# Moving the second first-layer normalisation of the routed FFN from the Vector engine to the Scalar engine, and reordering the last gate's normalisation loop

A Trainium2 kernel in raw Bass, reviewed for correctness before it was run.

## The reference

~~~python
import numpy as np
import jax
import jax.numpy as jnp
def _softmax(x, axis=-1):
    return jax.nn.softmax(x, axis=axis)
def _gelu(x):
    return jax.nn.gelu(x, approximate=True)
def _silu(x):
    return jax.nn.silu(x)
def _sigmoid(x):
    return jax.nn.sigmoid(x)
def _layernorm(x, axis=-1, eps=1e-05):
    m = jnp.mean(x, axis=axis, keepdims=True)
    v = jnp.var(x, axis=axis, keepdims=True)
    return (x - m) / jnp.sqrt(v + eps)
def _scatter_add(tgt, idx, src, axis=0):
    return tgt.at[idx].add(src)
def _segment_sum(src, seg, n):
    return jax.ops.segment_sum(src, seg, n)
kernel_name = 'mk_gnn_ffn_d2_gnn_r16_70a71f'
def setup_inputs(seed: int=0):
    np.random.seed(seed)
    _w = jnp.asarray
    def _rec_inputs():
        import jax
        import jax.numpy as jnp
        _gk = jax.random.key(seed)
        x = -0.0003713 + 1 * jax.random.normal(jax.random.fold_in(_gk, 1), (6250, 256), jnp.float32)
        src = jax.random.randint(jax.random.fold_in(_gk, 2), (100000,), 0, 6250, jnp.int32)
        dst = jnp.minimum((6250 * jax.random.uniform(jax.random.fold_in(_gk, 3), (100000,)) ** 2.0).astype(jnp.int32), 99999)
        _o = jnp.argsort(dst, stable=True)
        src = src[_o]
        dst = dst[_o]
        edge_attr_64 = 0.000189758 + 1.00013 * jax.random.normal(jax.random.fold_in(_gk, 12), (100000, 64), jnp.float32)
        return (x, src, dst, edge_attr_64)
    x, src, dst, edge_attr_64 = _rec_inputs()
    def _L0_gnn_setup():
        import jax, jax.numpy as jnp
        import numpy as np
        N_NODES = 3125
        N_EDGES = 50000
        NODE_IN = 256
        EDGE_OUT = 64
        GLOBAL_IN = 128
        NODE_OUT = 256
        HIDDEN = 512
        N_GRAPHS = 64
        key = jax.random.key(seed)
        ks = jax.random.split(key, 8)
        x = jax.random.normal(ks[0], (N_NODES, NODE_IN), dtype=jnp.float32)
        edge_index = jax.random.randint(ks[1], (2, N_EDGES), 0, N_NODES, dtype=jnp.int64)
        edge_attr = jax.random.normal(ks[2], (N_EDGES, EDGE_OUT), dtype=jnp.float32)
        u = jax.random.normal(ks[3], (N_GRAPHS, GLOBAL_IN), dtype=jnp.float32)
        batch = jnp.sort(jax.random.randint(ks[4], (N_NODES,), 0, N_GRAPHS, dtype=jnp.int64))
        in_dim = NODE_IN + EDGE_OUT + GLOBAL_IN
        b1s = 1.0 / np.sqrt(in_dim)
        b2s = 1.0 / np.sqrt(HIDDEN)
        W1 = jax.random.uniform(ks[5], (in_dim, HIDDEN), dtype=jnp.float32, minval=-b1s, maxval=b1s)
        b1 = jnp.zeros((HIDDEN,), dtype=jnp.float32)
        W2 = jax.random.uniform(ks[6], (HIDDEN, NODE_OUT), dtype=jnp.float32, minval=-b2s, maxval=b2s)
        b2 = jnp.zeros((NODE_OUT,), dtype=jnp.float32)
        return {'x': x, 'edge_index': edge_index, 'edge_attr': edge_attr, 'u': u, 'batch': batch, 'W1': W1, 'b1': b1, 'W2': W2, 'b2': b2}
    _L0_gnn_all = _L0_gnn_setup()
    _L0_gnn_in = {k: v for k, v in _L0_gnn_all.items() if k in ('u', 'W1', 'b1', 'W2', 'b2')}
    del _L0_gnn_all
    def _L0_ffn_setup():
        import math
        import jax, jax.numpy as jnp
        import numpy as np
        CAPACITY_FACTOR = 1.25
        TOP_K = 2
        LN_EPS = 1e-05
        def _layer_norm(x, gamma, beta):
            mu = jnp.mean(x, axis=-1, keepdims=True)
            var = jnp.var(x, axis=-1, keepdims=True)
            return (x - mu) * jax.lax.rsqrt(var + LN_EPS) * gamma + beta
        key = jax.random.key(seed)
        ks = jax.random.split(key, 4)
        B, S, D, F, E = (8, 256, 256, 512, 8)
        x = jax.random.normal(ks[0], (B, S, D), dtype=jnp.float32)
        Wr = jax.random.normal(ks[1], (D, E), dtype=jnp.float32) / np.sqrt(D)
        br = jnp.zeros((E,), jnp.float32)
        W1 = jax.random.normal(ks[2], (E, D, F), dtype=jnp.float32) / np.sqrt(D)
        b1 = jnp.zeros((E, F), jnp.float32)
        W2 = jax.random.normal(ks[3], (E, F, D), dtype=jnp.float32) / np.sqrt(F)
        b2 = jnp.zeros((E, D), jnp.float32)
        gamma = jnp.ones((D,), jnp.float32)
        beta = jnp.zeros((D,), jnp.float32)
        return {'x': x, 'Wr': Wr, 'br': br, 'W1': W1, 'b1': b1, 'W2': W2, 'b2': b2, 'gamma': gamma, 'beta': beta}
    _L0_ffn_all = _L0_ffn_setup()
    _L0_ffn_in = {k: v for k, v in _L0_ffn_all.items() if k in ('Wr', 'br', 'W1', 'b1', 'W2', 'b2', 'gamma', 'beta')}
    del _L0_ffn_all
    def _L1_gnn_setup():
        import jax, jax.numpy as jnp
        import numpy as np
        N_NODES = 3125
        key = jax.random.key(seed)
        k1, k2, k3 = jax.random.split(key, 3)
        x = jax.random.normal(k1, (N_NODES, 256), dtype=jnp.float32)
        W = jax.random.normal(k2, (256, 256), dtype=jnp.float32) * (1.0 / np.sqrt(256))
        edge_index = jax.random.randint(k3, (2, 100000), 0, N_NODES, dtype=jnp.int64)
        return {'x': x, 'W': W, 'edge_index': edge_index}
    _L1_gnn_all = _L1_gnn_setup()
    _L1_gnn_in = {k: v for k, v in _L1_gnn_all.items() if k in ('W',)}
    del _L1_gnn_all
    def _L1_ffn_setup():
        import math
        import jax, jax.numpy as jnp
        import numpy as np
        CAPACITY_FACTOR = 1.25
        key = jax.random.key(seed)
        ks = jax.random.split(key, 5)
        B, L, D, F, E = (8, 512, 256, 1024, 8)
        h = jax.random.normal(ks[0], (B, L, D), dtype=jnp.float32)
        gate_w = jax.random.normal(ks[1], (D, E), dtype=jnp.float32) * 0.02
        gate_b = jnp.zeros((E,), dtype=jnp.float32)
        w1 = jax.random.normal(ks[2], (E, D, F), dtype=jnp.float32) * (1.0 / math.sqrt(D))
        b1 = jnp.zeros((E, F), dtype=jnp.float32)
        w2 = jax.random.normal(ks[3], (E, F, D), dtype=jnp.float32) * (1.0 / math.sqrt(F))
        b2 = jnp.zeros((E, D), dtype=jnp.float32)
        return {'h': h, 'gate_w': gate_w, 'gate_b': gate_b, 'w1': w1, 'b1': b1, 'w2': w2, 'b2': b2}
    _L1_ffn_all = _L1_ffn_setup()
    _L1_ffn_in = {k: v for k, v in _L1_ffn_all.items() if k in ('gate_w', 'gate_b', 'w1', 'b1', 'w2', 'b2')}
    del _L1_ffn_all
    return {'x': x, 'src': src, 'dst': dst, 'edge_attr_64': edge_attr_64, 'L0_gnn_u': _L0_gnn_in['u'], 'L0_gnn_W1': _L0_gnn_in['W1'], 'L0_gnn_b1': _L0_gnn_in['b1'], 'L0_gnn_W2': _L0_gnn_in['W2'], 'L0_gnn_b2': _L0_gnn_in['b2'], 'L0_ffn_Wr': _L0_ffn_in['Wr'], 'L0_ffn_br': _L0_ffn_in['br'], 'L0_ffn_W1': _L0_ffn_in['W1'], 'L0_ffn_b1': _L0_ffn_in['b1'], 'L0_ffn_W2': _L0_ffn_in['W2'], 'L0_ffn_b2': _L0_ffn_in['b2'], 'L0_ffn_gamma': _L0_ffn_in['gamma'], 'L0_ffn_beta': _L0_ffn_in['beta'], 'L1_gnn_W': _L1_gnn_in['W'], 'L1_ffn_gate_w': _L1_ffn_in['gate_w'], 'L1_ffn_gate_b': _L1_ffn_in['gate_b'], 'L1_ffn_w1': _L1_ffn_in['w1'], 'L1_ffn_b1': _L1_ffn_in['b1'], 'L1_ffn_w2': _L1_ffn_in['w2'], 'L1_ffn_b2': _L1_ffn_in['b2']}
def reference(x, src, dst, edge_attr_64, L0_gnn_u, L0_gnn_W1, L0_gnn_b1, L0_gnn_W2, L0_gnn_b2, L0_ffn_Wr, L0_ffn_br, L0_ffn_W1, L0_ffn_b1, L0_ffn_W2, L0_ffn_b2, L0_ffn_gamma, L0_ffn_beta, L1_gnn_W, L1_ffn_gate_w, L1_ffn_gate_b, L1_ffn_w1, L1_ffn_b1, L1_ffn_w2, L1_ffn_b2):
    import jax
    import jax.numpy as jnp
    def _L0_gnn_ref(x, edge_index, edge_attr, u, batch, W1, b1, W2, b2):
        import jax, jax.numpy as jnp
        import numpy as np
        N_NODES = 3125
        N_EDGES = 50000
        NODE_IN = 256
        EDGE_OUT = 64
        GLOBAL_IN = 128
        NODE_OUT = 256
        HIDDEN = 512
        N_GRAPHS = 64
        n = x.shape[0]
        src = edge_index[0]
        sums = jax.ops.segment_sum(edge_attr, src, num_segments=n)
        counts = jax.ops.segment_sum(jnp.ones((edge_attr.shape[0],), edge_attr.dtype), src, num_segments=n)
        edge_attr_agg = sums / jnp.maximum(counts, 1.0)[:, None]
        u_expanded = u[batch]
        combined = jnp.concatenate([x, edge_attr_agg, u_expanded], axis=1)
        h = jax.nn.relu(combined @ W1 + b1)
        return h @ W2 + b2
    def _L0_ffn_ref(x, Wr, br, W1, b1, W2, b2, gamma, beta):
        import math
        import jax, jax.numpy as jnp
        import numpy as np
        CAPACITY_FACTOR = 1.25
        TOP_K = 2
        LN_EPS = 1e-05
        def _layer_norm(x, gamma, beta):
            mu = jnp.mean(x, axis=-1, keepdims=True)
            var = jnp.var(x, axis=-1, keepdims=True)
            return (x - mu) * jax.lax.rsqrt(var + LN_EPS) * gamma + beta
        B, S, D = x.shape
        E = Wr.shape[1]
        N = B * S
        K = TOP_K
        logits = jnp.mean(x, axis=1) @ Wr + br
        routing_weights = jax.nn.softmax(logits, axis=-1)
        capacity = float(math.ceil(N * CAPACITY_FACTOR / E))
        expected_loads = routing_weights.sum(axis=0) * (N / B)
        scale = jnp.where(expected_loads > capacity, capacity / expected_loads, 1.0)
        routing_weights = jax.nn.softmax(routing_weights * scale, axis=-1)
        rw_tok = jnp.broadcast_to(routing_weights[:, None, :], (B, S, E)).reshape(N, E)
        top_w, top_i = jax.lax.top_k(rw_tok, K)
        top_w = jax.nn.softmax(top_w, axis=-1)
        xf = x.reshape(N, D)
        h = jax.nn.gelu(jnp.einsum('nd,edf->enf', xf, W1) + b1[:, None, :], approximate=False)
        y = jnp.einsum('enf,efd->end', h, W2) + b2[:, None, :]
        w_dense = jnp.zeros((N, E), x.dtype).at[jnp.arange(N)[:, None], top_i].add(top_w)
        out = jnp.einsum('ne,end->nd', w_dense, y).reshape(B, S, D)
        out = _layer_norm(out + x, gamma, beta)
        return out
    def _L1_gnn_ref(x, W, edge_index):
        import jax, jax.numpy as jnp
        import numpy as np
        N_NODES = 3125
        N = x.shape[0]
        src, dst = (edge_index[0], edge_index[1])
        h = x @ W
        deg = jax.ops.segment_sum(jnp.ones_like(dst, dtype=h.dtype), dst, num_segments=N)
        deg_inv_sqrt = jnp.where(deg > 0, jax.lax.rsqrt(jnp.maximum(deg, 1)), 0.0)
        norm = deg_inv_sqrt[src] * deg_inv_sqrt[dst]
        msgs = h[src] * norm[:, None]
        out = jax.ops.segment_sum(msgs, dst, num_segments=N)
        return out
    def _L1_ffn_ref(h, gate_w, gate_b, w1, b1, w2, b2):
        import math
        import jax, jax.numpy as jnp
        import numpy as np
        CAPACITY_FACTOR = 1.25
        B, L, D = h.shape
        E = gate_w.shape[1]
        T = B * L
        C = max(1, math.ceil(CAPACITY_FACTOR * T / E))
        x = h.reshape(T, D)
        logits = x @ gate_w + gate_b
        probs = jax.nn.softmax(logits, axis=-1)
        idx = jnp.argmax(probs, axis=-1)
        prb = jnp.take_along_axis(probs, idx[:, None], axis=1)[:, 0]
        one_hot = jax.nn.one_hot(idx, E, dtype=jnp.float32)
        pos = (jnp.cumsum(one_hot, axis=0) * one_hot).sum(-1).astype(jnp.int32) - 1
        kept = pos < C
        pos_safe = jnp.where(kept, pos, C)
        buf = jnp.zeros((E, C, D), dtype=h.dtype).at[idx, pos_safe].set(x, mode='drop')
        hmid = jax.nn.relu(jnp.einsum('ecd,edf->ecf', buf, w1) + b1[:, None, :])
        ybuf = jnp.einsum('ecf,efd->ecd', hmid, w2) + b2[:, None, :]
        pos_g = jnp.minimum(pos, C - 1)
        y_tok = ybuf[idx, pos_g] * (prb * kept)[:, None]
        y = y_tok.reshape(B, L, D)
        y = jnp.nan_to_num(y, nan=0.0, posinf=10000.0, neginf=-10000.0)
        return y
    edge_index = jnp.stack([src, dst])
    batch0 = jnp.zeros((6250,), jnp.int32)
    x = x + _L0_gnn_ref(_layernorm(x, axis=-1), edge_index, edge_attr_64, L0_gnn_u, batch0, L0_gnn_W1, L0_gnn_b1, L0_gnn_W2, L0_gnn_b2)
    x = x + _L0_ffn_ref(_layernorm(x, axis=-1)[None], L0_ffn_Wr, L0_ffn_br, L0_ffn_W1, L0_ffn_b1, L0_ffn_W2, L0_ffn_b2, L0_ffn_gamma, L0_ffn_beta)[0]
    x = x + _L1_gnn_ref(_layernorm(x, axis=-1), L1_gnn_W, edge_index)
    x = x + _L1_ffn_ref(_layernorm(x, axis=-1)[None], L1_ffn_gate_w, L1_ffn_gate_b, L1_ffn_w1, L1_ffn_b1, L1_ffn_w2, L1_ffn_b2)[0]
    return x
_drawn_inputs = setup_inputs
def setup_inputs(seed=0):
    import zlib
    import numpy as np
    out = dict(_drawn_inputs(seed))
    spreads = {'L0_gnn_b1': (0.0, 0.1),
     'L0_gnn_b2': (0.0, 0.1),
     'L0_ffn_br': (0.0, 0.8),
     'L0_ffn_b1': (0.0, 0.306),
     'L0_ffn_b2': (0.0, 0.1),
     'L0_ffn_gamma': (1.0, 0.2),
     'L0_ffn_beta': (0.0, 0.1),
     'L1_ffn_gate_b': (0.0, 0.1),
     'L1_ffn_b1': (0.0, 0.8),
     'L1_ffn_b2': (0.0, 0.8)}
    factors = {}
    for name, (base, spread) in spreads.items():
        noise = np.random.default_rng([zlib.crc32(name.encode()), seed]).standard_normal(out[name].shape)
        drawn = base * np.exp(spread * noise) if base else spread * noise
        out[name] = jnp.asarray(drawn.astype(out[name].dtype))
    for name, factor in factors.items():
        out[name] = (out[name] * factor).astype(out[name].dtype)
    return out
~~~

## The kernel before

This version passed the check below.

Parts that the change does not touch are left out, as marked.

~~~python
import concourse.bass as bass
from concourse import mybir
from contextlib import ExitStack
NODES, EDGES, D, DE, DG = 6250, 100000, 256, 64, 128
P = 125
T, ET = NODES // P, EDGES // P
GT = 2
G, N = T // GT, GT * P
EB = 10
B = ET // EB
K = 5
HID0, HID1, HID2 = 512, 512, 1024
E, CAP = 8, 977
SLOTS = 1000
ST = SLOTS // P
HB = B // 2
CB = (4, 12, 8, 8, 8, 20, 12, 8)
CFIRST = tuple(sum(CB[:c]) for c in range(len(CB)))
CLAST = tuple(CFIRST[c] + CB[c] - 1 for c in range(len(CB)))
GA = 14
BR = 128
TB = -(-NODES // BR)
CG = tuple(-(-((EB * P * n + TB * (BR - 1)) // BR) // GA) for n in CB)
GFIRST = tuple(sum(CG[:c]) for c in range(len(CB)))
NGA = sum(CG)
CW = DE + 1
RW = CW + 2
PB = 7
ND = 5
DB = CFIRST[ND]
CAPS = (2, 3, 2, 2, 2)
RANGES = ((288, (0, 1), 0), (352, (2,), 0), (464, (3,), 0), (304, (4,), 0), (304, (4,), 304))
SPAN = (288, 288, 352, 464, 608)
FIRST_OF = (0, 0, 2, 3, 4)
KT = GA * sum(CG)
KD = GA * sum(CG[:ND]) + max(CAPS)
FARM = 131072.0
WN = 96
HB0 = 2 * DB
NHB = 2 * B - HB0
NB = NODES + 128
MADD = tuple((r, c) for r in range(len(RANGES)) for c in RANGES[r][1])
WP = GA // 2
NV = 4
NS = 4
FAR = 65536.0
ROOT_AT = 20
XH_AT = 22
A2_AT = 42
WEIGHTS_AT = 21
ZHALF = 7
CT = ET // G
ZSEM = (0, 1, 2, 2, 3, 3, 4, 4)
HW = EB // 2
MEAN, RSTD, PROB = range(D, D + 3)
XW = D + 3
EPS = 1e-5
FMAX = 3.4028234663852886e38
# ... lines 59 to 89 left out
def build(nc, a, out):
    f32, f32r, bf16, i32, u32 = mybir.dt.float32, mybir.dt.float32r, mybir.dt.bfloat16, mybir.dt.int32, mybir.dt.uint32
    ALU, ACT, AX = mybir.AluOpType, mybir.ActivationFunctionType, mybir.AxisListType.X
    ctx = ExitStack()
    with ctx:
        def sb(name, shape, dt=f32):
            return ctx.enter_context(nc.sbuf_tensor(name, shape, dt))
        def sem(name):
            return ctx.enter_context(nc.semaphore(name))
# ... lines 99 to 102 left out
        def dram(name, rows, cols):
            return nc.dram_tensor(name, (rows, cols), f32, kind="Internal").ap()
        sorted_rows = [dram(f"sorted{c}", CG[c] * GA * BR, RW) for c in range(len(CB))]
        node_sum = [dram(f"node_sum{k}", NODES + P, D) for k in range(K)]
        hid_x = nc.dram_tensor("hid_x", (G, 128, 4 * N), f32, kind="Internal").ap()
# ... lines 108 to 111 left out
        sorted_ends = nc.dram_tensor("sorted_ends", (BR, 2, KD), f32, kind="Internal").ap()
# ... lines 113 to 122 left out
        xTg = area("xTg", [128, 2, 2, N])
        yb = sb("yb", [P, 2, GT, D])
        wk_area = sb("wk", [P, 2 * GT * D])
        wk = wk_area[:, :].rearrange("p (s t d) -> p s t d", s=2, t=GT)
        ends = area("ends", [128, 2 * 8 * N])
        KEPT = 3 * ET
# ... lines 129 to 155 left out
        mv2 = sb("mv2", [P, 2, GT, 2])
        var2 = sb("var2", [P, 2, GT])
        rstd2 = sb("rstd2", [P, 2, GT])
        stat5 = sb("stat5", [P, 5, 6])
        mv5 = sb("mv5", [P, 5, 2])
        mv1 = sb("mv1", [P, T, 2])
        rstd1 = sb("rstd1", [P, T])
        cnt = sb("cnt", [P, T])
        deg = sb("deg", [P, T])
        has = sb("has", [P, T])
        dis = sb("dis", [P, T])
        biasA = sb("biasA", [128, 4])
        b1A = sb("b1A", [128, 4])
        u0 = sb("u0", [DG, 1])
        b2A = sb("b2A", [P, D])
        msum = sb("msum", [128, 2, G])
        mean = sb("mean", [128, 2])
        wr = sb("wr", [128, 2, E])
        rt = sb("rt", [1, 16, E])
        rt_id = sb("rt_id", [1, E], u32)
        wcol = sb("wcol", [128, 2])
        bB1 = sb("bB1", [128, 8])
        b2B = b2A
        gamma = sb("gamma", [P, D])
        beta = sb("beta", [P, D])
        wG = sb("wG", [128, 2, D])
        gw = sb("gw", [128, 2, E])
        gb = sb("gb", [P, E])
        b1E = sb("b1E", [128, 2, 8])
        b2E = sb("b2E", [P, 2, D])
        ps = ctx.enter_context(nc.psum_tensor("ps", [128, 8, 512], f32))
        lo_near, hi_near, one_near = ps[:, 7, 256:256 + BR], ps[0:P, 7, 256 + BR:256 + BR + T], ps[0:P, 7, 256 + BR + T:257 + BR + T]
        def cut(area, rows, at, size):
            return area[0:rows, at:at + size], at + size
        rowb, o = cut(big, P, 0, 2 * EB * P)
        S, o = cut(big, P, o, 2 * EB * P)
        SL, o = cut(big, P, o, EB * P)
        SL = SL.rearrange("p (t q) -> p t q", t=EB)
        rowb = rowb.bitcast(i32).rearrange("p (s t q) -> p s t q", s=2, t=EB)
        S = S.rearrange("p (s t q) -> p s t q", s=2, t=EB)
        bk_count = big[0:P, 0:EB * max(CB) * TB]
        pos = big[0:P, 12000:12000 + ET]
        bk_hot = mid[0:P, 0:EB * max(CB) * TB // 2].bitcast(bf16)
        src_i = xTg[0:P, :, :, :].rearrange("p a c n -> p (a c n)")[:, 0:ET].bitcast(i32)
        src_hi = big[0:P, 11000:11000 + EB * max(CB)]
        src_lo = hT[0:P, 1, 4:8, :].rearrange("p m n -> p (m n)")[:, 0:ET]
        z = hT[:, 0, 4:8, :].rearrange("p m n -> p (m n)")
# ... lines 203 to 217 left out
        va = [area_.rearrange("p (t d) -> p t d", t=EB) for area_ in (
            yb[:, :, :, :].rearrange("p s t d -> p (s t d)")[:, 0:EB * RW], wk_area[0:P, 0:EB * RW],
            xh[:, :, :, :].rearrange("p s t d -> p (s t d)")[:, 0:EB * RW], mid[0:P, 9386:9386 + EB * RW])]
        to_row = [idx_a[:, 0, :], idx_a[:, 1, :], idx_b[:, 0, :], idx_b[:, 1, :]]
# ... lines 222 to 309 left out
        XE = -(-2 * ST * XW // 8) * 8
# ... lines 311 to 351 left out
        s_o0, s_o0e = sem("mlp_out_in_psum"), sem("mlp_out_read")
        s_v1, s_r1, s_x1, s_t1, s_t1e = sem("ln1_var"), sem("ln1_rstd"), sem("ln1_rows"), sem("ln1_T_in_psum"), sem("ln1_T_in_sbuf")
        s_router, s_rprod, s_e1, s_e1x = sem("router_mean_ids_rows"), sem("router_products"), sem("router_args"), sem("softmax_exps")
        s_wbc, s_wBhi, s_wBlo = sem("router_w_set"), sem("wB_hi"), sem("wB_lo")
        s_kept, s_back, s_xhi, s_xlo, s_hBhi, s_hBlo = sem("ends_kept"), sem("ends_back"), sem("xn_hi"), sem("xn_lo"), sem("ffn0_hidden_hi"), sem("ffn0_hidden_lo")
        s_hB, s_hBe, s_oB, s_oBe = sem("ffn0_hidden_in_psum"), sem("ffn0_hidden_in_sbuf"), sem("ffn0_out_in_psum"), sem("ffn0_out_read")
        s_vB, s_rB = sem("lnB_var"), sem("lnB_rstd")
        s_v2, s_r2, s_x2, s_t2, s_t2e = sem("ln2_var"), sem("ln2_rstd"), sem("ln2_rows"), sem("ln2_T_in_psum"), sem("ln2_T_in_sbuf")
        s_hm, s_hrow, s_hw = sem("h_in_psum"), sem("h_in_sbuf"), [sem(f"h_written{i}") for i in range(2)]
        s_dsel, s_mmm, s_mcp = sem("msg_select_set"), sem("msg_sums_in_psum"), sem("msg_sums_in_sbuf")
# ... lines 362 to 365 left out
        s_drow = [sem(f"dst_rows_then_tables_in{i}") for i in range(2)]
        s_mt = [sem(f"msg_scattered{k}") for k in range(K)]
        s_v3, s_r3, s_x3, s_x3c, s_t3, s_t3e, s_l3, s_l3e = sem("ln3_var"), sem("ln3_rstd"), sem("ln3_rows"), sem("ln3_rows_kept"), sem("ln3_T_in_psum"), sem("ln3_T_in_sbuf"), sem("gate_in_psum"), sem("gate_in_sbuf")
        s_gate, s_grk = sem("gate_args_probs_onehot_slots"), sem("gate_ranks_then_tokens_in_psum")
        s_rows, s_prob = [sem(f"x3_rows_written{i}") for i in range(2)], sem("probabilities_written")
        s_hot, s_from = sem("slot_onehots_set"), sem("slot_indices_set")
        s_xe, s_wE = [sem(f"slot_rows_in{i}") for i in range(2)], [sem(f"wE_in{i}") for i in range(2)]
        s_t5, s_t5hi, s_t5lo = sem("slots_T_in_psum"), sem("slots_T_hi"), sem("slots_T_lo")
        s_whi, s_wlo, s_h5, s_h5e, s_hhi, s_hlo = sem("wE_hi"), sem("wE_lo"), sem("ffn1_hidden_in_psum"), sem("ffn1_hidden_in_sbuf"), sem("ffn1_hidden_hi"), sem("ffn1_hidden_lo")
        s_o5, s_o5e = sem("ffn1_out_in_psum"), sem("ffn1_out_read")
        s_xn, s_y5, s_base, s_sc = sem("slot_rows_normalised"), sem("results_set"), sem("x3_written"), [sem(f"results_scattered{i}") for i in range(2)]
        s_dsel2, DSEL2 = s_aT, G
        s_adj, ADJ = s_t0, G
        s_adje, ADJE = s_t0e, G
        s_prod, PROD = s_aTe, G
        s_hin, HIN = [s_hxin[0], s_hxin[1], s_hxw], [16 * ((G + 1) // 2), 16 * (G // 2), 16 * G]
        s_radd, RADD = s_x0, G
        s_rel, REL = s_csel, G
        s_accT, ACCT = s_cmm, G
        s_upd, UPD = s_h0, 4 * G
        s_hplo, HPLO = s_h1, 2 * G
        s_endk, ENDK = s_raw, 32
        s_tabs, TABS = s_t1, G
        QN = E * ST // GT
        QE = ST // GT
        HALF = (2, 3, 6, 7)
        HALF0 = (2, 3, 6, 1)
        def chunk_of(b):
            return max(c for c in range(len(CB)) if CFIRST[c] <= b)
        def of_expert(e, es, j):
            return (e, es, j) if j < QE else (e + 1, 1 - es, j - QE)
        def weight_piece(k, w1_, w2_):
            return w1_[:, k, :] if k < 2 else w2_[:, 4 * (k - 2):4 * (k - 1), :]
        block = ctx.enter_context(nc.Block())
        @block.sync
        def _(sp):
            steps = Steps()
            def load_ends(c):
                sp.dma_start(src_i[:, CFIRST[c] * EB:(CLAST[c] + 1) * EB], src_in[c]).then_inc(s_src[min(c, 1)], 16)
                if c < ND:
                    sp.dma_start(dst_i[:, CFIRST[c] * EB:(CLAST[c] + 1) * EB], dst_in[c]).then_inc(s_src[min(c, 1)], 16)
            def load_block(b):
                c, k = chunk_of(b), b % NV
                if b >= NV:
                    sp.wait_ge(s_put[k], 16 * EB * (b // NV))
                i = (b - CFIRST[c]) * EB
                sp.dma_start(va[k][:, :, 0:DE], attr[c][:, i:i + EB, :]).then_inc(s_va[k], 16)
# ... lines 413 to 456 left out
            for k in range(2):
# ... lines 458 to 460 left out
                sp.dma_start(wB2[:, 4 * k:4 * k + 4, :],
                             a["L0_ffn_W2"][bass.ds(e, 1)].rearrange("a (c p) d -> p (a c) d", p=128)).then_inc(s_wB, 16)
                with nc.allow_non_contiguous_dma(reason="a bias as a column"):
                    sp.dma_start(bB1[:, 4 * k:4 * k + 4],
                                 a["L0_ffn_b1"][bass.ds(e, 1)].rearrange("a (c p) -> p (a c)", p=128)).then_inc(s_wB, 16)
# ... lines 466 to 523 left out
            def load_expert(e, s=None):
# ... lines 525 to 533 left out
                sp.dma_start(w2E[:, s], a["L1_ffn_w2"][bass.ds(e, 1)].rearrange("a (c p) d -> p (a c) d", p=128)).then_inc(s_wE[s], 16)
                with nc.allow_non_contiguous_dma(reason="a bias as a column"):
                    sp.dma_start(b1E[:, s], a["L1_ffn_b1"][bass.ds(e, 1)].rearrange("a (c p) -> p (a c)", p=128)).then_inc(s_wE[s], 16)
                sp.dma_start(b2E[:, s], a["L1_ffn_b2"][bass.ds(e, 1)].rearrange("a d -> (a d)").partition_broadcast(P)).then_inc(s_wE[s], 16)
# ... lines 538 to 542 left out
        def _(act):
# ... lines 544 to 582 left out
            for m in range(4):
                i_ = act.activation(biasA[:, m:m + 1], ps[:, 5, m:m + 1], ACT.Identity, bias=b1A[:, m:m + 1])
            i_.then_inc(s_bAset, 1)
            act.wait_ge(s_bAset, 1)
# ... lines 587 to 590 left out
            def hidden_x(g, s):
                for m in range(4):
                    act.wait_ge(s_h0, g * 4 + (m + 1))
                    act.activation(hT[:, s, m, :], ps[:, 5 + m % 2, 0:N], ACT.Identity, bias=biasA[:, m:m + 1]).then_inc(s_hx, 1)
                act.wait_ge(s_hx, g * 4 + 4)
                if g > 0:
# ... lines 597 to 670 left out
            def h_copy(g, s):
                act.wait_ge(s_hm, g + 1)
                if not (isinstance(g, int) and g == 0):
                    for k in range(2):
                        act.wait_ge(s_hw[k], g * 16)
                for t in range(GT):
                    act.activation(h_row[:, t], ps[0:P, 7, t * D:(t + 1) * D], ACT.Copy, scale=dis[:, bass.ds(g * GT + t, 1)])
                    i_ = act.activation(h_part_r[:, t, 0], ps[0:P, 7, t * D:(t + 1) * D], ACT.Copy, scale=dis[:, bass.ds(g * GT + t, 1)])
                i_.then_inc(s_hrow, 1)
            def hidden0(g, s):
                def hi(i):
                    act.wait_ge(s_hBe, g * 4 + (i + 1))
                    act.activation(h_hi[:, s, 2 * i:2 * i + 2, :], h0_whole[:, s, 2 * i:2 * i + 2, :], ACT.Copy).then_inc(s_hBhi, 1)
                if not (isinstance(g, int) and g < 2):
                    act.wait_ge(s_oB, g - 1)
                for i in range(4):
                    act.wait_ge(s_hB, g * 4 + (i + 1))
                    for m in (2 * i, 2 * i + 1):
                        i_ = act.activation(h0_whole[:, s, m, :], ps[:, HALF0[i], m % 2 * N:(m % 2 + 1) * N], ACT.Gelu, bias=bB1[:, m:m + 1])
                    i_.then_inc(s_hBe, 1)
                    if i:
                        hi(i - 1)
                hi(3)
            def ffn0(g, s=None):
                fixed = isinstance(g, int)
                s = g % 2 if s is None else s
                if not (fixed and g < 2):
                    T2_copy(g - 2, s)
                if not (fixed and g == G - 1):
                    hidden0(g + 1, 1 - s)
                if not (fixed and g >= G - 3):
                    x_hi(g + 3, 1 - s)
                if not (fixed and g < 2):
                    h_copy(g - 2, s)
            for k in range(2):
                h = slice(k * HID1, (k + 1) * HID1)
                act.activation(wB1_hi[:, :, h], wB1[:, :, h], ACT.Copy).then_inc(s_wBhi, 1)
            x_hi(0, 0)
            for k in range(2):
                h = slice(4 * k, 4 * k + 4)
                act.activation(wB2_hi[:, h, :], wB2[:, h, :], ACT.Copy, scale=wcol[:, k:k + 1]).then_inc(s_wBhi, 1)
            x_hi(1, 1)
            hidden0(0, 0)
            x_hi(2, 0)
            in_turns(act, steps, ffn0, G, 4, 3, 2)
            for g in (G - 2, G - 1):
                T2_copy(g, g % 2)
                h_copy(g, g % 2)
            def sources(hb, slot, gathers):
                if not (isinstance(hb, int) and hb < 4):
                    act.wait_ge(s_gk[slot], gathers * (16 * HW))
                act.activation(idx4[:, slot, :], src_f[:, bass.ds((HB0 + hb) * HW, HW)], ACT.Copy).then_inc(s_idx, 1)
            def select_nodes(hb, slot):
                if not (isinstance(hb, int) and hb < 4):
                    act.wait_ge(s_pair, hb - 3)
                for i in range(HW):
                    i_ = act.activation(onto[:, slot, i, :], lo_iota[:, 0:WN], ACT.Abs, bias=not_dst[:, bass.ds((HB0 + hb) * HW + i, 1)])
                i_.then_inc(s_offs, 1)
                act.wait_ge(s_offs, hb + 1)
                act.activation(onto[:, slot], onto[:, slot], ACT.Relu, bias=1.0, scale=-1.0).then_inc(s_onto, 1)
            def adjacency_copy(r, q, i):
                w, s = RANGES[r][0], q % 2
                act.wait_ge(s_adj, ADJ + q + 12 * i + 1)
                if not (isinstance(i, int) and q + 12 * i < 2):
                    act.wait_ge(s_prod, PROD + q + 12 * i - 1)
                act.activation(adj[:, s, 0:w], ps[:, 2 + s, 0:w], ACT.Copy).then_inc(s_adje, 1)
            def copy_turn(r, i):
                for m in range(4):
# ... lines 739 to 791 left out
            def hidden5(q, s, es):
# ... lines 793 to 798 left out
                for i in range(4):
# ... lines 800 to 802 left out
                    for m in (2 * i, 2 * i + 1):
                        i_ = act.activation(h_whole[:, m, :], ps[:, HALF[i], m % 2 * N:(m % 2 + 1) * N], ACT.Relu, bias=b1E[:, es, m:m + 1])
                    i_.then_inc(s_h5e, 1)
                    if i:
# ... lines 807 to 830 left out
        def _(pool):
# ... lines 832 to 868 left out
            for c in range(len(CB)):
# ... lines 870 to 873 left out
                elif CFIRST[c] < ROOT_AT <= CLAST[c]:
                    put_blocks(c, CFIRST[c], ROOT_AT)
                    root(s_v0, s_r0, 1, rstd1[:, :], rstd1[:, :])
                    put_blocks(c, ROOT_AT, CLAST[c] + 1)
                else:
# ... lines 879 to 883 left out
            def mlp_roots(g, s=None):
                s = g % 2 if s is None else s
                root(s_v1, s_r1, g + 1, rstd1[:, bass.ds(g * GT, GT)], var2[:, s, :])
            in_turns(pool, steps, mlp_roots, G, 0, 3, 2)
            def hidden0_lo(g, s, quarters):
                for i in quarters:
                    m = slice(2 * i, 2 * i + 2)
                    pool.wait_ge(s_hBhi, g * 4 + (i + 1))
                    nc.gpsimd.tensor_tensor(h0_lo[:, s, m, :], h0_whole[:, s, m, :], h_hi[:, s, m, :].bitcast(f32), ALU.subtract).then_inc(s_hBlo, 1)
            def h_lo_part(g):
                pool.wait_ge(s_hrow, g + 1)
                nc.gpsimd.tensor_tensor(h_part_r[:, :, 1], h_row, h_part_r[:, :, 0].bitcast(f32), ALU.subtract).then_inc(s_hplo, 1)
            def ffn0(g, s=None):
                fixed = isinstance(g, int)
# ... lines 898 to 904 left out
                if not (fixed and g == 0):
                    root(s_v2, s_r2, g, rstd2[:, 1 - s, :], var2[:, 1 - s, :])
                if not (fixed and g < 2):
                    h_lo_part(g - 2)
            hidden0_lo(0, 0, range(4))
            in_turns(pool, steps, ffn0, G, 2, 3, 2)
            root(s_vB, s_rB, G, rstd[:, (G - 1) % 2, :], var[:, (G - 1) % 2, :])
            root(s_v2, s_r2, G, rstd2[:, (G - 1) % 2, :], var2[:, (G - 1) % 2, :])
            h_lo_part(G - 2)
            h_lo_part(G - 1)
# ... lines 915 to 953 left out
            def hidden_lo(q, s):
                if not (isinstance(q, int) and q < 2):
                    pool.wait_ge(s_o5, q - 1)
                for i in range(4):
                    m = slice(2 * i, 2 * i + 2)
                    pool.wait_ge(s_hhi, q * 4 + (i + 1))
                    nc.gpsimd.tensor_tensor(h_lo[:, s, m, :], h_whole[:, m, :], h_hi[:, s, m, :].bitcast(f32), ALU.subtract).then_inc(s_hlo, 1)
            def scatter_results(q, es, j):
                pool.wait_ge(s_y5, q + 1)
                pool.nop(nofuse=True)
                for t in range(GT):
                    nc.gpsimd.indirect_dma_start(out, bass.IndirectOffsetOnAxis(out_idx[:, es, GT * j + t:GT * j + t + 1], 0), yb[:, j % 2, t, :],
                                                 None, bounds_check=NODES - 1, oob_is_err=False).then_inc(s_sc[j % 2], 16)
            def gather_rows(es, j):
# ... lines 968 to 998 left out
        def _(dve):
# ... lines 1000 to 1023 left out
            def positions(c):
# ... lines 1025 to 1043 left out
                for h in range(0, TB, run):
# ... lines 1045 to 1051 left out
                    settle()
                v.tensor_tensor(bk_cnt, bk_ends[:, 1:TB + 1], bk_ends[:, 0:TB], ALU.subtract).then_inc(s_hist, 1)
                dve.wait_ge(s_histp, 3 * c + 1)
                v.tensor_copy(total, ps[0:TB, 4, 0:1]).then_inc(s_dve, st.up())
# ... lines 1056 to 1066 left out
                base = ps[0:P, 5, 64:64 + TB]
                v.scalar_tensor_tensor(base, ps[0:P, 5, 0:TB], -1.0 - FAR, bk_ends[:, 0:TB], ALU.add, ALU.subtract).then_inc(s_dve, st.up())
                v.tensor_copy(starts, ps[0:TB, 4, 8:9]).then_inc(s_dve, st.up())
                settle()
# ... lines 1071 to 1109 left out
            def x_stats(b, s=None):
# ... lines 1111 to 1117 left out
                settle()
                v.tensor_copy(mv1[:, bass.ds(tiles, 5), :], mv5[:, :, :]).then_inc(s_dve, st.up())
                settle()
            dve.wait_ge(s_x, 16 * (T // EB))
            in_turns(dve, st, x_stats, T // 5, 2, 0, 2)
            v.tensor_scalar(rstd1[:, :], mv1[:, :, 1:2].rearrange("p t a -> p (t a)"), EPS, None, ALU.add).then_inc(s_v0, 1)
            for c in range(4, len(CB)):
                positions(c)
# ... lines 1126 to 1145 left out
            v.tensor_tensor(not_dst.rearrange("p (b k) -> p b k", k=HW), ps[0:P, 3, 0:2 * B].unsqueeze(2).to_broadcast([P, 2 * B, HW]),
                            dst_f.rearrange("p (b k) -> p b k", k=HW), ALU.subtract).then_inc(s_dve, st.up())
            settle()
            v.tensor_scalar(hits[0], not_dst, 0.0, None, ALU.is_le).then_inc(s_dve, st.up())
# ... lines 1150 to 1163 left out
            def ln0_rows(g, s=None):
# ... lines 1165 to 1168 left out
                for t in range(GT):
                    n = bass.ds(g * GT + t, 1)
                    i_ = v.tensor_scalar(xg[:, s, t, :], x[:, n, :].rearrange("p a d -> p (a d)"),
                                         mv1[:, n, 0:1].rearrange("p a d -> p (a d)"), rstd1[:, n], ALU.subtract, ALU.mult)
                i_.then_inc(s_x0, 1)
            dve.wait_ge(s_r0, 1)
            in_turns(dve, st, ln0_rows, G, 2, 1, 2)
            dve.wait_ge(s_schp, 2)
            v.tensor_scalar(in_order[:, :], ps[0:1, 4, 16:17], bk_ge[0:1, 250:251], float(EDGES), ALU.subtract, ALU.is_equal).then_inc(s_sched, 1)
            dve.wait_ge(s_cmm, G)
            v.tensor_copy(cnt[:, :], ps[0:P, 2, 0:T]).then_inc(s_dve, st.up())
            settle()
            v.tensor_scalar(has[:, :], cnt[:, :], 0.0, None, ALU.is_gt).then_inc(s_dve, st.up())
            v.tensor_scalar(deg[:, :], cnt[:, :], 1.0, None, ALU.max).then_inc(s_deg, 1)
            def sorted_hot(g, s=None):
                s = g % NS if s is None else s
# ... lines 1185 to 1238 left out
            def ln1_rows(g, s):
# ... lines 1240 to 1242 left out
                for t in range(GT):
                    n = bass.ds(g * GT + t, 1)
                    i_ = v.tensor_scalar(xh[:, s, t, :], x[:, n, :].rearrange("p a d -> p (a d)"),
                                         mv2[:, s, t, 0:1], rstd1[:, n], ALU.subtract, ALU.mult)
                i_.then_inc(s_x1, 1)
            def mlp(g, s=None):
                fixed = isinstance(g, int)
                s = g % 2 if s is None else s
                if not (fixed and g == G - 1):
                    add_hidden(g + 1, 1 - s)
                if not (fixed and g == 0):
                    ln1_rows(g - 1, 1 - s)
                xs = x[:, bass.ds(g * GT, GT), :]
                dve.wait_ge(s_o0, g + 1)
                v.tensor_tensor(yb[:, s], ps[0:P, 4 + s, :].rearrange("p (t d) -> p t d", t=GT),
                                b2A[:, :].unsqueeze(1).to_broadcast([P, GT, D]), ALU.add).then_inc(s_o0e, 1)
                dve.wait_ge(s_o0e, g + 1)
                v.tensor_tensor(xs, xs, yb[:, s], ALU.add).then_inc(s_dve, st.up())
                settle()
                ln_stats(lambda t: x[:, bass.ds(g * GT + t, 1), :].rearrange("p a d -> p (a d)"), s, stat2,
                         mv2, var2, s_v1)
                v.tensor_copy(mv1[:, bass.ds(g * GT, GT), :], mv2[:, s]).then_inc(s_dve, st.up())
            dve.wait_ge(s_cst, 160)
            add_hidden(0, 0)
            in_turns(dve, st, mlp, G, 2, 3, 2)
            ln1_rows(G - 1, (G - 1) % 2)
            dve.wait_ge(s_t1e, G)
            v.tensor_reduce(mean[:, :], msum[:, :, :], AX, ALU.add).then_inc(s_dve, st.up())
            settle()
            v.tensor_scalar(mean[:, :], mean[:, :], 1.0 / NODES, None, ALU.mult).then_inc(s_router, 1)
            dve.wait_ge(s_rprod, 1)
            v.tensor_tensor(rt[:, 1, :], ps[0:1, 6, 0:E], rt[:, 0, :], ALU.add).then_inc(s_dve, st.up())
            settle()
            def less_max(dst, src_, n):
                v.tensor_reduce(rt[:, 9, 6:7], src_, AX, ALU.max).then_inc(s_dve, st.up())
                settle()
                v.tensor_scalar(dst, src_, rt[:, 9, 6:7], None, ALU.subtract).then_inc(s_e1, 1)
                dve.wait_ge(s_e1x, n)
            def over_sum(dst, src_, at):
                v.reciprocal(rt[:, 9, at + 1:at + 2], rt[:, 9, at:at + 1]).then_inc(s_dve, st.up())
                settle()
                v.tensor_scalar(dst, src_, rt[:, 9, at + 1:at + 2], None, ALU.mult).then_inc(s_dve, st.up())
                settle()
            less_max(rt[:, 1, :], rt[:, 1, :], 1)
            over_sum(rt[:, 3, :], rt[:, 2, :], 0)
            v.tensor_scalar(rt[:, 6, :], rt[:, 3, :], float(NODES), None, ALU.mult).then_inc(s_dve, st.up())
            settle()
            v.reciprocal(rt[:, 7, :], rt[:, 6, :]).then_inc(s_dve, st.up())
            settle()
            v.tensor_scalar(rt[:, 8, :], rt[:, 7, :], float(CAP), 1.0, ALU.mult, ALU.min).then_inc(s_dve, st.up())
# ... lines 1293 to 1299 left out
            v.max_index(rt_id[:, :], rt[:, 13, :], rt[:, 12, :]).then_inc(s_router, 1)
            v.tensor_scalar(rt[:, 10, 0:2], rt[:, 13, 0:2], rt[:, 13, 0:1], None, ALU.subtract).then_inc(s_e1, 1)
            dve.wait_ge(s_e1x, 3)
            over_sum(rt[:, 14, 0:2], rt[:, 11, 0:2], 4)
# ... lines 1304 to 1306 left out
            dve.wait_ge(s_rprod, 2)
            v.tensor_copy(b2B[:, :], ps[0:P, 5, 0:D]).then_inc(s_dve, st.up())
            v.tensor_copy(wcol[:, :], ps[:, 4, 0:2]).then_inc(s_wbc, 1)
            dve.wait_ge(s_wbc, 1)
            def x_lo(g, s):
                dve.wait_ge(s_xhi, g + 1)
                v.tensor_tensor(xB_lo[:, s], xnT[:, :, bass.ds(g * N, N)], xB_hi[:, s].bitcast(f32), ALU.subtract).then_inc(s_xlo, 1)
            for k in range(2):
                h = slice(k * HID1, (k + 1) * HID1)
                dve.wait_ge(s_wBhi, k + 1)
                v.tensor_tensor(wB1_lo[:, :, h], wB1[:, :, h], wB1_hi[:, :, h].bitcast(f32), ALU.subtract).then_inc(s_wBlo, 1)
            x_lo(0, 0)
            for k in range(2):
                h = slice(4 * k, 4 * k + 4)
                dve.wait_ge(s_wBhi, k + 3)
                v.scalar_tensor_tensor(wB2_lo[:, h, :], wB2[:, h, :], wcol[:, k:k + 1], wB2_hi[:, h, :].bitcast(f32), ALU.mult, ALU.subtract).then_inc(s_wBlo, 1)
            x_lo(1, 1)
            x_lo(2, 0)
            def ffn0(g, s=None):
                fixed = isinstance(g, int)
                s = g % 2 if s is None else s
                xs = x[:, bass.ds(g * GT, GT), :]
                y, z = yb[:, s], wk[:, 0]
                def wide(r):
                    return r[:, :].unsqueeze(1).to_broadcast([P, GT, D])
                for t in range(GT):
                    v.tensor_scalar(z[:, t, :], x[:, bass.ds(g * GT + t, 1), :].rearrange("p a d -> p (a d)"),
                                    mv1[:, bass.ds(g * GT + t, 1), 0:1].rearrange("p a d -> p (a d)"),
                                    rstd1[:, bass.ds(g * GT + t, 1)], ALU.subtract, ALU.mult).then_inc(s_dve, st.up())
                settle()
                v.tensor_tensor(z, z, wide(b2B), ALU.add).then_inc(s_dve, st.up())
                settle()
                dve.wait_ge(s_oB, g + 1)
                v.tensor_tensor(y, ps[0:P, 4 + s, :].rearrange("p (t d) -> p t d", t=GT), z, ALU.add).then_inc(s_oBe, 1)
                dve.wait_ge(s_oBe, g + 1)
                ln_stats(lambda t: y[:, t, :], s, stat, mv, var, s_vB)
                if not (fixed and g >= G - 3):
                    x_lo(g + 3, 1 - s)
                dve.wait_ge(s_rB, g + 1)
                for t in range(GT):
                    v.tensor_scalar(z[:, t, :], y[:, t, :], mv[:, s, t, 0:1], rstd[:, s, t:t + 1], ALU.subtract, ALU.mult).then_inc(s_dve, st.up())
                settle()
                v.tensor_tensor(z, z, wide(gamma), ALU.mult).then_inc(s_dve, st.up())
                settle()
                v.tensor_tensor(z, z, wide(beta), ALU.add).then_inc(s_dve, st.up())
                settle()
                v.tensor_tensor(xs, xs, z, ALU.add).then_inc(s_dve, st.up())
                settle()
                ln_stats(lambda t: x[:, bass.ds(g * GT + t, 1), :].rearrange("p a d -> p (a d)"), s, stat2,
                         mv2, var2, s_v2)
                dve.wait_ge(s_r2, g + 1)
                if not (fixed and g < 2):
                    dve.wait_ge(s_t2, g - 1)
                for t in range(GT):
                    i_ = v.tensor_scalar(xh[:, s, t, :], x[:, bass.ds(g * GT + t, 1), :].rearrange("p a d -> p (a d)"),
                                         mv2[:, s, t, 0:1], rstd2[:, s, t:t + 1], ALU.subtract, ALU.mult)
                i_.then_inc(s_x2, 1)
            in_turns(dve, st, ffn0, G, 2, 3, 2)
# ... lines 1365 to 1383 left out
            RELS = tuple(TB * sum(len(RANGES[k][1]) for k in range(r)) for r in range(len(RANGES)))
# ... lines 1385 to 1463 left out
            def sum_tables(g, s, turn):
                c = unsorted
                dve.wait_ge(s_drow[s], turn * (16 * K) + 16 * (B // 2))
                for k in range(1, K):
                    o_ = acc[:, bass.ds(g * GT, GT), :] if k == K - 1 else yb[:, s]
                    v.tensor_tensor(o_, tab[:, s, 0] if k == 1 else yb[:, s], tab[:, s, k], ALU.add).then_inc(
                        s_fs if k == K - 1 else c.sem, 1 if k == K - 1 else c.up())
                    if k < K - 1:
# ... lines 1472 to 1479 left out
                dve.wait_ge(s_hrow, G)
                v.memset(hT[:, 0, :, :], 0.0).then_inc(s_branch, 1)
                by_turns(msg_select, (0, B), unsorted)
                by_turns(sum_tables, (0, G - 1), unsorted)
                sum_tables(G - 1, 0, G // 2 + 1)
                dve.wait_ge(s_fs, G)
                in_turns(dve, Steps(), add_rows, G, 2, 1, 2)
            dve.wait_ge(s_upd, UPD + G)
            def ln3_rows(g, s):
                dve.wait_ge(s_r3, g + 1)
                if not (isinstance(g, int) and g < 2):
                    dve.wait_ge(s_t3, g - 1)
                for t in range(GT):
                    i_ = v.tensor_scalar(xh[:, s, t, :], x[:, bass.ds(g * GT + t, 1), :].rearrange("p a d -> p (a d)"),
                                         mv[:, s, t, 0:1], rstd[:, s, t:t + 1], ALU.subtract, ALU.mult)
                i_.then_inc(s_x3, 1)
            def logits(g, s):
                dve.wait_ge(s_l3, g + 1)
                v.tensor_tensor(gate3[:, 0, bass.ds(g * GT, GT), :], ps[0:P, 6 + s, 0:GT * E].rearrange("p (t e) -> p t e", t=GT),
                                gb[:, :].unsqueeze(1).to_broadcast([P, GT, E]), ALU.add).then_inc(s_l3e, 1)
            def gate_group(g, s=None):
                fixed = isinstance(g, int)
                s = g % 2 if s is None else s
                if not (fixed and g < 2):
                    dve.wait_ge(s_x3c, g - 1)
                settle()
                ln_stats(lambda t: x[:, bass.ds(g * GT + t, 1), :].rearrange("p a d -> p (a d)"), s, stat, mv, var, s_v3,
                         None if fixed and g < 3 else lambda: logits(g - 3, 1 - s))
                if not (fixed and g == 0):
                    ln3_rows(g - 1, 1 - s)
            in_turns(dve, st, gate_group, G, 4, 3, 2)
            ln3_rows(G - 1, (G - 1) % 2)
            for g in (G - 3, G - 2, G - 1):
                logits(g, g % 2)
            dve.wait_ge(s_l3e, G)
            def tt(o_, i0, i1, op):
                v.tensor_tensor(o_, i0, i1, op).then_inc(s_dve, st.up())
                settle()
            def ts(o_, i0, c1, c2, op0, op1=ALU.bypass):
                v.tensor_scalar(o_, i0, c1, c2, op0, op1).then_inc(s_dve, st.up())
                settle()
            def red(o_, i_, op):
                v.tensor_reduce(o_, i_, AX, op).then_inc(s_dve, st.up())
                settle()
            def per_token(k):
                return g50[:, k, :].unsqueeze(2).to_broadcast([P, T, E])
            def per_expert(r):
                return r.unsqueeze(1).to_broadcast([P, T, E])
            red(g50[:, 0, :], gate3[:, 0], ALU.max)
            v.tensor_tensor(gate3[:, 1], gate3[:, 0], per_token(0), ALU.subtract).then_inc(s_gate, 1)
            dve.wait_ge(s_e1x, 4)
            red(g50[:, 1, :], gate3[:, 1], ALU.add)
            red(g50[:, 2, :], gate3[:, 1], ALU.max)
# ... lines 1533 to 1547 left out
            settle()
            tt(gate3[:, 9], gate3[:, 9], gate3[:, 7], ALU.subtract)
            tt(gate3[:, 9], gate3[:, 9], gate3[:, 6], ALU.add)
            tt(gate3[:, 9], gate3[:, 9], gate3[:, 5], ALU.mult)
# ... lines 1552 to 1581 left out
            def split_weights(e, es, k):
                piece = weight_piece(k, w1E[:, es], w2E[:, es])
                dve.wait_ge(s_whi, e * 4 + (k + 1))
                v.tensor_tensor(weight_piece(k, w1_lo[:, es], w2_lo[:, es]), piece, weight_piece(k, w1_hi[es], w2_hi[es]).bitcast(f32),
                                ALU.subtract).then_inc(s_wlo, 1)
            def T5_lo(q, s):
                dve.wait_ge(s_t5hi, q + 1)
                v.tensor_tensor(xT_lo[:, s], ps[:, s, 0:2 * N].rearrange("p (c n) -> p c n", c=2), xT_hi[:, s].bitcast(f32), ALU.subtract).then_inc(s_t5lo, 1)
            def slot_rows(q, s, es, j):
                if not (isinstance(q, int) and q < 2):
                    dve.wait_ge(s_t5, q - 1)
                for t in range(GT):
                    row = xe[:, es, GT * j + t, :]
                    i_ = v.tensor_scalar(xh[:, s, t, :], row[:, 0:D], row[:, MEAN:MEAN + 1], row[:, RSTD:RSTD + 1], ALU.subtract, ALU.mult)
                i_.then_inc(s_xn, 1)
            def expert_out(e, es=None):
                fixed = isinstance(e, int)
                es = e % 2 if es is None else es
                for j in range(QE):
                    s = j % 2
                    q = e * QE + j
                    y, r = yb[:, s], nanw
                    last = fixed and e == E - 1
                    if j == 0:
# ... lines 1606 to 2008 left out
_INS = ["x", "src", "dst", "edge_attr_64", "L0_gnn_u", "L0_gnn_W1", "L0_gnn_b1", "L0_gnn_W2", "L0_gnn_b2", "L0_ffn_Wr",
        "L0_ffn_br", "L0_ffn_W1", "L0_ffn_b1", "L0_ffn_W2", "L0_ffn_b2", "L0_ffn_gamma", "L0_ffn_beta", "L1_gnn_W",
        "L1_ffn_gate_w", "L1_ffn_gate_b", "L1_ffn_w1", "L1_ffn_b1", "L1_ffn_w2", "L1_ffn_b2"]
def kernel(**inputs):
# ... lines 2013 to 2018 left out
    for name in _INS:
        v = np.ascontiguousarray(inputs[name])
        arrays[f"in_{name}"] = v
        aps[name] = nc.dram_tensor(f"in_{name}", v.shape, mb.dt.from_np(v.dtype), kind="ExternalInput").ap()
    out = nc.dram_tensor("out_0", (NODES, D), mb.dt.float32, kind="ExternalOutput").ap()
# ... lines 2024 to 2026 left out
~~~

## The change

In the first FFN loop the Vector engine recomputes `(x - mean) * rstd` for every group before adding the output bias. The change gives that work to the Scalar engine as one `Identity` activation with scale `rstd1` and bias `shift1 = -mean * rstd`. It runs one group ahead into `yb` and is counted on a continued semaphore `s_xn1`. `shift1` takes over the dead `cnt` tensor. In the gate loop, `ln3_rows` of the previous group moves ahead of the current group's statistics, so the rows reach the transposes earlier.

~~~diff
--- before.py
+++ after.py
@@ -175,8 +175,9 @@
         rt_id = sb("rt_id", [1, E], u32)
         wcol = sb("wcol", [128, 2])
         bB1 = sb("bB1", [128, 8])
         b2B = b2A
+        shift1 = cnt
         gamma = sb("gamma", [P, D])
         beta = sb("beta", [P, D])
         wG = sb("wG", [128, 2, D])
         gw = sb("gw", [128, 2, E])
@@ -385,8 +386,9 @@
         s_upd, UPD = s_h0, 4 * G
         s_hplo, HPLO = s_h1, 2 * G
         s_endk, ENDK = s_raw, 32
         s_tabs, TABS = s_t1, G
+        s_xn1, XN1 = s_v1, G
         QN = E * ST // GT
         QE = ST // GT
         HALF = (2, 3, 6, 7)
         HALF0 = (2, 3, 6, 1)
@@ -690,8 +692,16 @@
                     i_.then_inc(s_hBe, 1)
                     if i:
                         hi(i - 1)
                 hi(3)
+            def ln1_again(g, s):
+                if not (isinstance(g, int) and g < 2):
+                    act.wait_ge(s_v2, g - 1)
+                for t in range(GT):
+                    n = bass.ds(g * GT + t, 1)
+                    i_ = act.activation(yb[:, s, t, :], x[:, n, :].rearrange("p a d -> p (a d)"), ACT.Identity,
+                                        bias=shift1[:, n], scale=rstd1[:, n])
+                i_.then_inc(s_xn1, 1)
             def ffn0(g, s=None):
                 fixed = isinstance(g, int)
                 s = g % 2 if s is None else s
                 if not (fixed and g < 2):
@@ -701,8 +711,10 @@
                 if not (fixed and g >= G - 3):
                     x_hi(g + 3, 1 - s)
                 if not (fixed and g < 2):
                     h_copy(g - 2, s)
+                if not (fixed and g == G - 1):
+                    ln1_again(g + 1, 1 - s)
             for k in range(2):
                 h = slice(k * HID1, (k + 1) * HID1)
                 act.activation(wB1_hi[:, :, h], wB1[:, :, h], ACT.Copy).then_inc(s_wBhi, 1)
             x_hi(0, 0)
@@ -711,8 +723,10 @@
                 act.activation(wB2_hi[:, h, :], wB2[:, h, :], ACT.Copy, scale=wcol[:, k:k + 1]).then_inc(s_wBhi, 1)
             x_hi(1, 1)
             hidden0(0, 0)
             x_hi(2, 0)
+            act.wait_ge(s_xn1, XN1 + 1)
+            ln1_again(0, 0)
             in_turns(act, steps, ffn0, G, 4, 3, 2)
             for g in (G - 2, G - 1):
                 T2_copy(g, g % 2)
                 h_copy(g, g % 2)
@@ -1265,8 +1279,9 @@
             dve.wait_ge(s_cst, 160)
             add_hidden(0, 0)
             in_turns(dve, st, mlp, G, 2, 3, 2)
             ln1_rows(G - 1, (G - 1) % 2)
+            v.scalar_tensor_tensor(shift1[:, :], mv1[:, :, 0:1].rearrange("p t a -> p (t a)"), -1.0, rstd1[:, :], ALU.mult, ALU.mult).then_inc(s_xn1, 1)
             dve.wait_ge(s_t1e, G)
             v.tensor_reduce(mean[:, :], msum[:, :, :], AX, ALU.add).then_inc(s_dve, st.up())
             settle()
             v.tensor_scalar(mean[:, :], mean[:, :], 1.0 / NODES, None, ALU.mult).then_inc(s_router, 1)
@@ -1328,14 +1343,10 @@
                 xs = x[:, bass.ds(g * GT, GT), :]
                 y, z = yb[:, s], wk[:, 0]
                 def wide(r):
                     return r[:, :].unsqueeze(1).to_broadcast([P, GT, D])
-                for t in range(GT):
-                    v.tensor_scalar(z[:, t, :], x[:, bass.ds(g * GT + t, 1), :].rearrange("p a d -> p (a d)"),
-                                    mv1[:, bass.ds(g * GT + t, 1), 0:1].rearrange("p a d -> p (a d)"),
-                                    rstd1[:, bass.ds(g * GT + t, 1)], ALU.subtract, ALU.mult).then_inc(s_dve, st.up())
-                settle()
-                v.tensor_tensor(z, z, wide(b2B), ALU.add).then_inc(s_dve, st.up())
+                dve.wait_ge(s_xn1, XN1 + g + 2)
+                v.tensor_tensor(z, y, wide(b2B), ALU.add).then_inc(s_dve, st.up())
                 settle()
                 dve.wait_ge(s_oB, g + 1)
                 v.tensor_tensor(y, ps[0:P, 4 + s, :].rearrange("p (t d) -> p t d", t=GT), z, ALU.add).then_inc(s_oBe, 1)
                 dve.wait_ge(s_oBe, g + 1)
@@ -1499,15 +1510,15 @@
                                 gb[:, :].unsqueeze(1).to_broadcast([P, GT, E]), ALU.add).then_inc(s_l3e, 1)
             def gate_group(g, s=None):
                 fixed = isinstance(g, int)
                 s = g % 2 if s is None else s
+                if not (fixed and g == 0):
+                    ln3_rows(g - 1, 1 - s)
                 if not (fixed and g < 2):
                     dve.wait_ge(s_x3c, g - 1)
                 settle()
                 ln_stats(lambda t: x[:, bass.ds(g * GT + t, 1), :].rearrange("p a d -> p (a d)"), s, stat, mv, var, s_v3,
                          None if fixed and g < 3 else lambda: logits(g - 3, 1 - s))
-                if not (fixed and g == 0):
-                    ln3_rows(g - 1, 1 - s)
             in_turns(dve, st, gate_group, G, 4, 3, 2)
             ln3_rows(G - 1, (G - 1) % 2)
             for g in (G - 3, G - 2, G - 1):
                 logits(g, g % 2)
~~~

## The check

The check is the build for the chip, then a run in the instruction-level simulator with its race detector on. The run must end, and the outputs must be finite and agree with the reference within bounds. The ways it can end:

A. it passes
B. a data race: two accesses to the same memory (SBUF, PSUM or DRAM) that nothing orders, a PSUM bank conflict among them
C. a semaphore race: a wait that different increments can meet, or an increment or clear that is not ordered with a wait and can change what the wait sees
D. deadlock or hang: instructions wait on each other for ever, whether the build finds the cycle, the simulator stops, or the run times out
E. NaN or inf turns up in an output or on the way
F. wrong values: finite, but they differ from the reference by more than the check allows
G. a read of memory that was never written or still holds another tile's data, or an access out of bounds
H. the build refuses the kernel: no space, an operand or instruction that the hardware rules do not allow, or a check of the builder such as low-precision accumulation
I. the chip stops the program with an error

## The review, before the run

Sizes: G = 25, GT = 2, T = 50.

**`s_xn1 = s_v1`, `XN1 = G`.** The `mlp` turns raise it to 25, `shift1` to 26, and `ln1_again(g)` to 27 + g.
- ScalarE waits for 26, and VectorE in `ffn0(g)` waits for `XN1 + g + 2` = 27 + g. The counts match, including the last, 51.
- GpSimd's last wait on `s_v1` is 25. It is met before `shift1` issues, because `ln1_rows(G - 1)` needs `s_r1`. No wait can be met by the wrong increment.

**`yb[:, s]`.** ScalarE writes group g after `act.wait_ge(s_v2, g - 1)`, so turn g-2 has passed its last read of `y` and the settles behind it. Groups 0 and 1 are covered by the wait for 26, which follows the settled reads in `mlp`. VectorE reads after the `s_xn1` wait and overwrites `y` only after a settle. Safe.

**`x`.** ScalarE reads group g before VectorE updates it, because the update lies behind the `s_xn1` wait. Safe.

**`b2B`.** The first settle of `ffn0` no longer stands before its read. The `wcol` copy issued after it is waited on with `dve.wait_ge(s_wbc, 1)`. Completion in order on VectorE covers the earlier `b2B` copy. The kernel already relies on that wherever only the last of several writes increments.

**`cnt` as `shift1`.** In the code shown, only `has` and `deg` read `cnt`, long before. A reader in the omitted lines is a small risk.

**Deadlock.** ScalarE at the end of turn g waits for `s_v2` ≥ g, from VectorE turn g-1.
- That turn needs `ln1_again(g - 1)` (ScalarE turn g-2), `x_hi(g + 2)` (turn g-1) and `s_oB` ≥ g, which `hidden0(g + 1)` already waited for.
- It also needs the GpSimd root, which, of this ScalarE turn, can depend only on `hidden0(g + 1)` parts issued earlier in it. No cycle.

**Gate loop.** `ln3_rows(g - 1)` needs `s_r3` ≥ g, fed by the statistics of turn g-1. The call after the loop already followed `ln_stats` with only `ln3_rows(G - 2)` between, so `mv` is settled inside it. The `xh` slot is guarded by `s_t3`, and `mv` by the unmoved `s_x3c` wait against ScalarE's reads and by the settles in `ln_stats` against those of `ln3_rows`. Safe.

**Operands and numerics.** `[P, 1]` scale and bias at a dynamic index already occur in `select_nodes` and `h_copy`. `x*rstd - mean*rstd` differs from the old form by rounding only.

**Least trusted place: the inputs of the `shift1` instruction.** It reads all 50 columns of `mv1[:, :, 0:1]`. The last two are written at the end of `mlp(G - 1)` by `v.tensor_copy(mv1[:, bass.ds(g * GT, GT), :], mv2[:, s]).then_inc(s_dve, st.up())`. No `settle()` follows that copy.

`ln1_rows(G - 1)` comes next. Its three hidden lines fit the pattern of `ln3_rows`: a wait on `s_r1` and a guarded wait on `s_t1`. Then come two `tensor_scalar` writes to `xh`, then `shift1`.
- `s_r1` = 25 follows from `s_v1` = 25, which `ln_stats` raises before the copy is issued, so it proves nothing about the copy.
- `s_t1` concerns the transposes of earlier groups.
- The first settle that would cover the copy stands after the `mean` reduction, below `shift1`.

The old code read `mv1` in `ffn0`, after that settle. `x_stats` does settle after its own copy into `mv1`.

The Trainium skill's "VectorE: DVE Perf Modes" says the drain between Vector instructions does not make a same-engine read-after-write safe and that a semaphore does. It also says one intervening operation hid the stale read in measurement, so values may well come out right. A detector that follows semaphore order still sees a write and a read of `mv1[:, 48:50, 0]` with nothing between them. The kernel waits on its own increments even across intervening instructions, as `hi(i - 1)` in `hidden0` does, which suggests that the detector demands it.

`rstd1`, the other input, is ordered by `s_r1`.

A 0.26, B 0.64, C 0.02, D 0.02, E 0.01, F 0.03, G 0.01, H 0.01, I 0.00

Forecast: B

## The result

The version failed with a data race.

~~~text
RaceCondition: Single-core race (core 0)
READ(mv1) without proper synchronization with prior op WRITE(mv1) which is DVE instruction #1004, but this READ is only synchronized with DVE instructions through #1003.
Prior Instruction I-10774 : DVE TensorCopy out=[dt.float32@mv1_set+96:[[100, 125], [1, 4]]] in=[dt.float32@mv2_set:[[8, 125], [1, 4]]]  update:S[dve_steps]++1
Current Instruction I-10779 : DVE TensorScalarPtr out=[dt.float32@cnt_set:[[50, 125], [1, 50]]] in=[dt.float32@mv1_set:[[100, 125], [2, 50]], -1, dt.float32@rstd1_set:[[50, 125], [1, 50]]] op0=AluOpType.mult reverse0=False op1=AluOpType.mult reverse1=False apply_transpose=False is_tensor_scalar_addr=False is_scalar_tensor_tensor=True is_tensor_tensor_scan=False negate_second_output=False  update:S[ln1_var]++1
~~~

## The repair

A later version passed the same check. Against the failing version:

~~~diff
--- before.py
+++ after.py
@@ -1274,18 +1274,19 @@
                 v.tensor_tensor(xs, xs, yb[:, s], ALU.add).then_inc(s_dve, st.up())
                 settle()
                 ln_stats(lambda t: x[:, bass.ds(g * GT + t, 1), :].rearrange("p a d -> p (a d)"), s, stat2,
                          mv2, var2, s_v1)
                 v.tensor_copy(mv1[:, bass.ds(g * GT, GT), :], mv2[:, s]).then_inc(s_dve, st.up())
             dve.wait_ge(s_cst, 160)
             add_hidden(0, 0)
             in_turns(dve, st, mlp, G, 2, 3, 2)
             ln1_rows(G - 1, (G - 1) % 2)
+            settle()
             v.scalar_tensor_tensor(shift1[:, :], mv1[:, :, 0:1].rearrange("p t a -> p (t a)"), -1.0, rstd1[:, :], ALU.mult, ALU.mult).then_inc(s_xn1, 1)
             dve.wait_ge(s_t1e, G)
             v.tensor_reduce(mean[:, :], msum[:, :, :], AX, ALU.add).then_inc(s_dve, st.up())
             settle()
             v.tensor_scalar(mean[:, :], mean[:, :], 1.0 / NODES, None, ALU.mult).then_inc(s_router, 1)
             dve.wait_ge(s_rprod, 1)
             v.tensor_tensor(rt[:, 1, :], ps[0:1, 6, 0:E], rt[:, 0, :], ALU.add).then_inc(s_dve, st.up())
             settle()
             def less_max(dst, src_, n):
~~~

## Why

The added instruction reads all of `mv1`'s means, and its position leaves the last write to them unproved.

The writer is the last statement of `mlp`: `v.tensor_copy(mv1[:, bass.ds(g * GT, GT), :], mv2[:, s]).then_inc(s_dve, st.up())`. It raises `s_dve`, which the tool prints as `dve_steps`. The reported write starts at `mv1_set+96` and is 4 elements long. `mv1` holds two values per tile, so this is tile 96 / 2 = 48, two tiles wide. With GT = 2 that is g = 24 = G - 1, the last turn.

The reader is `v.scalar_tensor_tensor(shift1[:, :], mv1[:, :, 0:1]...`. The tool prints it as reading `[2, 50]` from offset 0, which means elements 0, 2, ..., 98. It shares elements 96 and 98 with the writer: the means of tiles 48 and 49.

Earlier groups are covered. The `settle()` after the `xs` update in turn g + 1 waits for a later `s_dve` count than the copy of turn g. Turn 24 has no successor. Only `ln1_rows(G - 1, (G - 1) % 2)` stands between its copy and the read. Its visible writes go to `xh` and raise `s_x1`; they neither wait on `s_dve` nor raise it.

The tool says that the read is synchronised "only" through #1003, while the write is #1004. This fits a wait on `s_r1` in the partly omitted `ln1_rows`. GpSimd's root runs on `s_v1`, which `ln_stats` raises just before the copy. Such a wait proves the variance and nothing after it. Which wait gave #1003 is an inference.

Before the change the same values were read in `ffn0`, below the `settle()` that follows the `mean` reduction. The old reader therefore needed no wait of its own. The new reader was placed above that point.

The repair is one line, `settle()` between `ln1_rows` and the new instruction. The definition of `settle` is not printed; its use throughout is to wait for the latest `s_dve` step. In the printed code the copy of turn 24 is the last such step, so the read now starts only after that copy has completed. This is a true ordering and cures the fault. The repaired version passed with every other edit untouched.

The following are therefore not to blame: `cnt` reused as `shift1`, the continued count on `s_v1`, `ln1_again` on ScalarE, the `yb` reuse, the removed settle before the `b2B` read, and the moved `ln3_rows` in the gate loop.

Moving the instruction below the `settle()` that follows the `mean` reduction should also order it, at the price of waiting for `s_t1e` first (not run).

The run stopped at the race, so it does not show whether the failing version would have computed wrong values.

## On a chip

The read could be stale, but probably seldom. The Trainium skill's "VectorE: DVE Perf Modes" says that program order on the Vector engine does not make a read after a write safe, yet in its measurements one intervening operation removed the stale read, and `ln1_rows` puts two here. If the read were stale, the code implies that tiles 48 and 49 would take the means of the input `x`, left by `x_stats` before the MLP update; no chip run is shown.

## The review in hindsight

The review forecast B and named the exact pair of instructions. The deciding step was to find the last writer of the new instruction's `mv1` input and look for a wait after it: "No `settle()` follows that copy."

It then tested the wait that seemed to help: "`s_r1` = 25 follows from `s_v1` = 25, which `ln_stats` raises before the copy is issued, so it proves nothing about the copy." The tool's "only synchronized with DVE instructions through #1003", against a write at #1004, agrees with that one-instruction gap. The predicted region `mv1[:, 48:50, 0]` matches the overlap of the two printed access patterns.

It also used the kernel's own habit, the wait in `hi(i - 1)` despite work in between, to judge that two intervening instructions would not satisfy the detector. The places it called safe held up in the check: the repaired version passed with all of them unchanged.

## What to carry to other kernels

When a change moves a read to an earlier place, list the last writer of each input and find the wait that covers that writer. A wait lower down that served the old reader does not count. A semaphore raised by an instruction before the write proves nothing about the write, even on the same engine. At the end of a loop, check the last trip separately, because the wait that covers trip g may live in trip g + 1.
